# A change to a kernel

A Trainium2 kernel in raw Bass. Each change is traced through the code before it is run; then its result is given, and at the end why.

## The inputs

From the reference program:

~~~python
kernel_name = 'mk_flamingo_gated_d1_seqx_r4_b667d5'
~~~

The reference program's inputs, by name, type and shape:

~~~text
x: float32 [4, 512, 256]
ctx_1024: float32 [4, 1601, 256]
itok_BxS_0_511: int32 [4, 512]
g_xattn: float32 [1]
g_ffn: float32 [1]
L0_xattn_Wq: float32 [256, 256]
L0_xattn_Wkv: float32 [512, 256]
L0_xattn_Wo: float32 [256, 256]
L0_ffn_gate_w: float32 [8, 256]
L0_ffn_w1: float32 [8, 256, 1024]
L0_ffn_b1: float32 [8, 1024]
L0_ffn_w2: float32 [8, 1024, 256]
L0_ffn_b2: float32 [8, 256]
~~~

## The kernel

This version passes the check below. Parts that the changes do not touch are left out, as marked.

~~~python
import itertools
from contextlib import ExitStack, nullcontext
import concourse.bass as bass
from concourse import mybir
P = 128
F32 = mybir.dt.float32
F16 = mybir.dt.float16
BF16 = mybir.dt.bfloat16
I32 = mybir.dt.int32
U8 = mybir.dt.uint8
U32 = mybir.dt.uint32
ALU = mybir.AluOpType
# ... lines 13 to 19 left out
def flamingo_layer(nc, x, ctx_in, seg, g_xattn, g_ffn, Wq, Wkv, Wo, gate_w, w1, b1, w2, b2, out):
    B, S, D = x.shape
    CTX = ctx_in.shape[1]
    E, _, F = w1.shape
# ... lines 24 to 28 left out
    HALF = P // 2
    N_FULL = (B * S * TOP_K + E * (HALF - 1)) // P
    SURE = (B * S * TOP_K - E * HALF) // P
    PAIRS = E // 2
    NL = N_FULL + PAIRS
    JOBS = []
    for f in range(N_FULL):
        JOBS.append((False, f))
        if f % 6 == 0 and 0 < f < SURE:
            JOBS.append((True, f // 6 - 1))
    NT, ALWAYS = len(JOBS), SURE + PAIRS
    EVEN = [SURE // E + (r < SURE % E) for r in range(E)]
    FIRST_AT = [sum(EVEN[0:r]) for r in range(E)]
    assert NT == NL and JOBS.index((True, PAIRS - 1)) == ALWAYS - 4 and JOBS[ALWAYS] == (False, SURE)
    N_TOK = B * S
# ... lines 44 to 51 left out
    XD = D + E
    xd = nc.dram_tensor("tokens_split", (N_TOK, XD), F32).ap()
# ... lines 54 to 61 left out
    xd_v = xd.rearrange("(t p) d -> t p d", p=P)
    xd_comb = xd.rearrange("(t p) d -> p t d", p=P)[:, :, D:XD]
    out_rows = out.rearrange("b s d -> (b s) d")
    out_v = out_rows.rearrange("(t p) d -> t p d", p=P)
    with ExitStack() as ctx:
# ... lines 67 to 205 left out
        slot_odd = sb("slot_odd", [HALF, PAIRS], I32)
        slot_row = over(1740, NL).bitcast(I32)
# ... lines 208 to 212 left out
        xg = [sel0[:, XD * i:XD * i + XD] for i in range(4)]
        xg16 = [g[:, 0:D].bitcast(F16) for g in xg]
        xT = [sel0_16[:, 2176 + 512 * i:2688 + 512 * i].rearrange("p (a c) -> p a c", a=4) for i in range(2)]
        y_sb = [sel3[:, 256 * i:256 * i + 256] for i in range(4)]
# ... lines 217 to 247 left out
        names = """unused x_in0 x_in1 x_in2 x_in3 seg_in wkv_in ctx_in0 ctx_in1 wraw_in small_in w_in0 w_in1 consts cast_consts
# ... lines 249 to 256 left out
            rt shifts_ok rt_exp comb_ok rt_ps row_ps row_ok pad_hot_ok pad_ps pad_ok span_ps span_ok from_ps from_ok prev_ok tables list_ps tile_ps tile_ok prev_ps comb_in
            half_tables rows_ps
            slot_w_ok gathered0 gathered1 gathered2 gathered3 xT_ps xT_ok xT_in0 xT_in1 h_ps silu_ok hhi_ok hlo_ok y_half y_ps y_low_ok y_sum_ok y_ok scattered out_done""".split()
        s = {n: sem(n) for n in names}
        block = ctx.enter_context(nc.Block(no_gpsimd_drain=True))
        def wait(eng, name, value):
            if not isinstance(value, int) or value > 0:
                eng.wait_ge(s[name], value)
# ... lines 265 to 273 left out
        def expert_steps(step, lead, lag):
            for q in range(-lead, NT + lag):
                step(q, q % 4, lambda d: 0 <= q + d < NT)
# ... lines 277 to 288 left out
        def is_pair(q):
            return JOBS[q][0]
        def list_column(q):
            pair, n = JOBS[q]
            return N_FULL + n if pair else n
        def weight_column(q, i):
            return list_column(q) + i * PAIRS
        def scatters_ahead(q):
            return q + sum(pair for pair, _ in JOBS[0:max(q, 0)])
        def rows_of_half(i):
            return slice(HALF * i, HALF * i + HALF)
        def tile_count(eng):
            return eng.value_load(tiles_i[0:1, 0:1], min_val=SURE, max_val=N_FULL)
        def filled(eng, tiles, q):
            return eng.If(tiles > JOBS[q][1]) if q >= ALWAYS else nullcontext()
        def expert_at(eng, q):
            n = JOBS[q][1]
            return eng.value_load(tile_e[0:1, n:n + 1], min_val=0, max_val=E - 1)
        def expert_in_pair(eng, q, i):
            rank = 2 * JOBS[q][1] + i
# ... lines 309 to 314 left out
        def at(v):
            return slice(v, v + 1) if isinstance(v, int) else bass.ds(v, 1)
        def spread_mid(ap, n):
            return ap.rearrange("p (o c) -> p o c", o=1).to_broadcast([P, n, ap.shape[1]])
        def place(v):
            return w_parts[:, at(v), :, :].rearrange("p u a c -> p (u a c)").bitcast(F32)
        def part(v, a):
            return w_parts[:, at(v), a, :].rearrange("p u c -> p (u c)")
# ... lines 323 to 332 left out
        def weights_in(eng, t):
            e, k = t // 2, t % 2
            rows = (w1_rows, w2_rows)[k]
# ... lines 336 to 338 left out
            eng.dma_start(dst, rows[e * n:e * n + n, :].rearrange("(k p) n -> p k n", p=P)).then_inc(s[f"w_in{k}"], 16)
        @block.sync
        def _(sp):
# ... lines 342 to 350 left out
            def chunk(n, done, src, dst):
                sp.dma_start(ctx_g, ctx_rows[bass.ds(src, P), :]).then_inc(s["g_ctx"], 16)
                sp.wait_ge(s["g_kv"], n + 1)
                sp.dma_start(kv_all[bass.ds(dst, P), :], kv_g).then_inc(s["g_stored"], 16)
                wait(sp, "g_stored", done * 16 + 16)
                sp.sem_inc(s["unused"], 1)
            general = flag(sp)
            with sp.If(general > 0):
                with sp.Fori(0, B) as b:
# ... lines 360 to 363 left out
                    for i in range(WIN - 1):
                        sp.dma_start(kv_all[bass.ds(b * CTX_ROWS + (CTX + i), 1), :], kv_g[P - 1:P, :])\
                            .then_inc(s["g_stored"], 16)
                    wait(sp, "g_stored", b * (16 * (CHUNKS + WIN)) + 16 * (CHUNKS + WIN))
# ... lines 368 to 402 left out
            sp.wait_ge(s["rt"], RT_LIST)
            tiles = tile_count(sp)
            def tokens_turned(q):
                with filled(sp, tiles, q):
                    sp.wait_ge(s[f"gathered{q % 4}"], 16 * (q // 4 + 1))
                    wait(sp, "h_ps", q * 2 - 2)
# ... lines 409 to 415 left out
            wait(sp, "scattered", tiles * 16 + E * 16)
            sp.sem_inc(s["unused"], 1)
        @block.gpsimd
        def _(pool):
# ... lines 420 to 438 left out
            def first_norms(n, some):
                pool.wait_ge(s["aggr1"], some.stop)
                pool.tensor_scalar(rstd1[:, some], mv1[:, some, 1], EPS, None, ALU.add).then_inc(s["var1"], 1)
# ... lines 442 to 447 left out
            first_norms(1, slice(0, TPB))
# ... lines 449 to 457 left out
            def norms(u, n):
                some, i = slice(u % 4, u % 4 + n), norm_call(u)
                wait(pool, "x2_ok", u + n - 4)
                if u < LATE:
                    pool.wait_ge(s["squared"], u + n)
                    pool.tensor_scalar(var2[:, 0:n], mv2[:, some, 1], X_SCALE ** -2 / D ** 3, X_SCALE ** -2 * EPS,
                                       ALU.mult, ALU.add).then_inc(s["var2_ok"], 1)
                else:
                    pool.wait_ge(s["aggr2"], u + n - LATE)
                    pool.tensor_scalar(var2[:, 0:n], mv2[:, some, 1], EPS, X_SCALE ** -2, ALU.add, ALU.mult)\
                        .then_inc(s["var2_ok"], 1)
                pool.wait_ge(s["var2_ok"], i + 1)
                pool.tensor_tensor(rstd2[:, some], var2[:, 0:n], half[:, 0:n], ALU.pow).then_inc(s["rstd2_ok"], 1)
                if u == T - 1:
                    return
                pool.wait_ge(s["rstd2_ok"], i + 1)
                for c in range(some.start, some.stop):
                    last = pool.tensor_scalar(shift2[:, c:c + 1], mv2[:, c:c + 1, 0], rstd2[:, c:c + 1],
                                              -1.0 / D if u < LATE else -1.0, ALU.mult, ALU.mult)
                last.then_inc(s["shift2_ok"], 1)
            def gather(first, last):
                with pool.If(general < 1):
                    for u in range(first, last):
                        if u % TPB == 0:
                            pool.wait_ge(s[f"kv_out{u // TPB}"], 16)
                        wait(pool, "aT_ps", u - SLOTS + 1)
                        pool.indirect_dma_start(slot(u).rearrange("p j c -> p (j c)"), None, kv_near[u // TPB],
                                                bass.IndirectOffsetOnAxis(win_near[:, u:u + 1], 0))\
                            .then_inc(s[f"sel_in{u % SLOTS}"], 16)
                with pool.Else():
                    for u in range(first, last):
                        wait(pool, "aT_ps", u - SLOTS + 1)
                        pool.indirect_dma_start(slot(u).rearrange("p j c -> p (j c)"), None, kv_all,
                                                bass.IndirectOffsetOnAxis(win_all[:, u:u + 1], 0))\
                            .then_inc(s[f"sel_in{u % SLOTS}"], 16)
            def remainder(u):
                pool.wait_ge(s["x2hi_ok"], u + 1)
                pool.tensor_tensor(split_at(u)[:, D:2 * D], x2[:, u % 2, :], split_at(u)[:, 0:D], ALU.subtract)\
                    .then_inc(s["xsplit_ok"], 1)
            def shifts(some, found):
                pool.wait_ge(s["rt"], found)
                first = r_m8[:, some, 0:1].to_broadcast([P, some.stop - some.start, E])
                pool.tensor_tensor(r_tmp[:, some, :], logit[:, some, :], first, ALU.subtract).then_inc(s["shifts_ok"], 1)
            gather(0, TPB)
            first_norms(2, slice(TPB, T))
            for t in range(T - 1):
                if t >= 1:
                    values(t - 1)
                if t >= 4 and t % 2 == 0:
                    norms(t - 4, 2)
                if 0 < t < 3:
                    gather(t + 3, t + 4)
                elif t == 3:
                    gather(6, 8)
                elif 3 < t < T - 4:
                    gather(t + 4, t + 5)
                if 4 <= t < T - 2:
                    remainder(t - 4)
            values(T - 2)
            remainder(T - 6)
            norms(T - 4, 1)
            remainder(T - 5)
            norms(T - 3, 1)
            remainder(T - 4)
            norms(T - 2, 1)
            remainder(T - 3)
            shifts(slice(0, SEEN), RT_SEEN)
            norms(T - 1, 1)
            remainder(T - 2)
            remainder(T - 1)
            shifts(slice(SEEN, T), RT_TOP)
            pool.wait_ge(s["rt_exp"], 2)
            pool.wait_ge(s["rt"], RT_CUM)
            late = slice(SEEN, T)
            pool.tensor_scalar(r_p[:, late, :], r_ex[:, late, :], gate2[:, 0:1], None, ALU.mult).then_inc(s["comb_ok"], 1)
            pool.wait_ge(s["comb_ok"], 1)
            pool.tensor_tensor(r_p[:, late, :], r_p[:, late, :], r_m16[:, late, :], ALU.mult).then_inc(s["comb_ok"], 1)
            pool.wait_ge(s["rt"], RT_INVERSE)
            pool.wait_ge(s["comb_ok"], 2)
            pool.tensor_tensor(r_comb[:, late, :], r_p[:, late, :], inverse(late), ALU.mult).then_inc(s["comb_ok"], 1)
            for n in range(3):
                pool.wait_ge(s[f"xd_out{n}"], 16 * ((T - n + 2) // 3))
            pool.wait_ge(s["comb_in"], 32)
            pool.wait_ge(s["rt"], RT_SLOT)
            tiles = []
            def moe(q, k, live):
                if live(1):
                    if q == -1:
                        pool.wait_ge(s["rt"], RT_LIST)
                        tiles.append(tile_count(pool))
                    with filled(pool, tiles[0] if tiles else None, q + 1):
                        column = list_column(q + 1)
                        if is_pair(q + 1):
                            e = [expert_in_pair(pool, q + 1, i) for i in range(2)]
                            turned(pool, q + 1)
                            for i in range(2):
                                product = pool.tensor_tensor(slot_w[:, at(weight_column(q + 1, i))],
                                                             xg[(k + 1) % 4][:, bass.ds(e[i] + D, 1)],
                                                             valid[:, at(column)], ALU.mult)
                            product.then_inc(s["slot_w_ok"], 1)
                        else:
                            e = expert_at(pool, q + 1)
                            turned(pool, q + 1)
                            pool.tensor_tensor(slot_w[:, at(column)], xg[(k + 1) % 4][:, bass.ds(e + D, 1)],
                                               valid[:, at(column)], ALU.mult).then_inc(s["slot_w_ok"], 1)
                if live(4):
                    with filled(pool, tiles[0] if tiles else None, q + 4):
                        if q + 4 == JOBS.index((True, 0)):
                            pool.wait_ge(s["rt"], RT_HALF)
                        wait(pool, "slot_w_ok", q + 1)
                        pool.indirect_dma_start(xg[k], None, xd,
                                                bass.IndirectOffsetOnAxis(slot_row[:, at(list_column(q + 4))], 0))\
                            .then_inc(s[f"gathered{k}"], 16)
                if live(-1):
                    if q == 1:
# ... lines 573 to 579 stand in the diff
                            pool.indirect_dma_start(out_rows, bass.IndirectOffsetOnAxis(even, 0), y[0:HALF, :], None,
                                                    compute_op=ALU.add).then_inc(s["scattered"], 16)
                            pool.wait_ge(s["scattered"], scatters_ahead(q - 1) * 16 + 16)
                            pool.indirect_dma_start(out_rows, bass.IndirectOffsetOnAxis(slot_odd[:, at(m)], 0),
                                                    y[HALF:P, :], None, compute_op=ALU.add).then_inc(s["scattered"], 16)
                        else:
                            pool.indirect_dma_start(out_rows, bass.IndirectOffsetOnAxis(slot_row[:, at(column)], 0),
                                                    y, None, compute_op=ALU.add).then_inc(s["scattered"], 16)
            expert_steps(moe, 4, 1)
            wait(pool, "scattered", tiles[0] * 16 + E * 16)
            pool.sem_inc(s["unused"], 1)
        @block.scalar
        def _(act):
            act.dma_start(ctx0[:, 0, :], ctx_first[:, 0, :]).then_inc(s["ctx_in0"], 16)
            act.dma_start(xs[:, 0:TPB, :], x_v[:, 0:TPB, :]).then_inc(s["x_in0"], 16)
            act.dma_start(xs[:, TPB:2 * TPB, :], x_v[:, TPB:2 * TPB, :]).then_inc(s["x_in1"], 16)
            act.dma_start(gates[:, 0:1], g_xattn.rearrange("(o n) -> o n", o=1).to_broadcast([P, 1]))\
                .then_inc(s["small_in"], 16)
            act.dma_start(gates[:, 1:2], g_ffn.rearrange("(o n) -> o n", o=1).to_broadcast([P, 1]))\
                .then_inc(s["small_in"], 16)
            act.dma_start(b1_raw, b1.rearrange("e (c p) -> (e c) p", p=P)).then_inc(s["small_in"], 16)
            act.dma_start(b2_raw, b2.rearrange("e (c p) -> (e c) p", p=P)).then_inc(s["small_in"], 16)
            act.dma_start(gate_raw, gate_w).then_inc(s["small_in"], 16)
            act.wait_ge(s["ctxT_ps"], 1)
            act.activation(ctxT[:, 0, :, :].rearrange("p k c -> p (k c)"), ps[:, 0, 0:256], ACT.Copy)\
                .then_inc(s["ctxT_ok"], 1)
            act.wait_ge(s["wkvT_ps"], 1)
            act.activation(WkvT[:, 0, :], ps[:, 2, :], ACT.Copy).then_inc(s["wkvT_ok0"], 1)
            general = flag(act)
            def chunk(n):
                act.wait_ge(s["g_ctxT_ps"], n + 1)
                act.activation(ctxT_g.rearrange("p k c -> p (k c)"), ps[:, 6, 0:256], ACT.Copy).then_inc(s["g_ctxT"], 1)
                act.wait_ge(s["g_kv_ps"], n + 1)
                act.activation(kv_g, ps[:, 5, :], ACT.Copy).then_inc(s["g_kv"], 1)
            with act.If(general > 0):
                with act.Fori(0, B * (CHUNKS + 1)) as n:
                    chunk(n)
            def keys_values(b):
                act.wait_ge(s["kv_ps"], b + 1)
                act.activation(kv_sb[:, b, :], kv_bank[b], ACT.Copy).then_inc(s["kv_ok"], 1)
            keys_values(0)
            def first_x(u):
                act.wait_ge(s["shift1_ok"], 1 if u < TPB else 2)
                wait(act, "xnT_ps", u - 1)
                wait(act, "squared", u - 5)
                act.activation(xn[:, u % 2, :], xs[:, u, :], ACT.Identity, scale=rstd1[:, u:u + 1],
                               bias=shift1[:, u:u + 1]).then_inc(s["xn_ok"], 1)
            def first_turned(u):
                act.wait_ge(s["xnT_ps"], u + 1)
                wait(act, "q_ps", u)
                act.activation(xnT[:, :, :].rearrange("p k c -> p (k c)"), ps_t[:, 0:256], ACT.Copy)\
                    .then_inc(s["xnT_ok"], 1)
            def exponentials(t):
                act.wait_ge(s["shifted"], t + 1)
                act.activation(weight[t % 2].rearrange("p j h -> p (j h)"),
                               score[t % 2].rearrange("p j h -> p (j h)"), ACT.Exp,
                               scale=float(HD) ** -0.5).then_inc(s["exped"], 1)
            def attended(u):
                act.wait_ge(s["aT_ps"], u + 1)
                wait(act, "o_ps", u)
                act.activation(aT[:, :, :].rearrange("p k c -> p (k c)"), ps_a[:, 0:256], ACT.Copy)\
                    .then_inc(s["aT_ok"], 1)
            def squares(u):
                n = u % 2
                act.wait_ge(s["x1_ok"], u + 1)
                act.wait_ge(s["xnT_ps"], min(u + 5, T))
                act.activation(xn[:, n, :], xs[:, u, :], ACT.Square, scale=-float(D), bias=mv2[:, u % 4, 0:1],
                               accum_out=mv2[:, u % 4, 1:2]).then_inc(s["squared"], 1)
            def second_x(u):
                n, c = u % 2, u % 4
                act.wait_ge(s["shift2_ok"], norm_call(u) + 1)
                wait(act, "x2T_ps", u - 1)
                wait(act, "xsplit_ok", u - 1)
                act.activation(x2[:, n, :], xs[:, u, :], ACT.Identity, scale=rstd2[:, c:c + 1],
                               bias=shift2[:, c:c + 1]).then_inc(s["x2_ok"], 1)
            def first_half(u):
                if u < T - 1:
                    act.wait_ge(s["x2_ok"], u + 1)
                else:
                    act.wait_ge(s["x2_last"], 1)
                if u < T - 3:
                    wait(act, f"xd_out{u % 3}", 16 * (u // 3))
                act.activation(split_at(u)[:, 0:D], x2[:, u % 2, :], ACT.Copy).then_inc(s["x2hi_ok"], 1)
            def token_out(u):
                act.wait_ge(s["xsplit_ok"], u + 1)
                act.dma_start(xd_v[u][:, 0:D], split_at(u).bitcast(F32)).then_inc(s[f"xd_out{u % 3}"], 16)
            def second_turned(u):
                act.wait_ge(s["x2T_ps"], u + 1)
                wait(act, "logit_ps", u if u < LATE else u - 1)
                act.activation(x2T_at(u).rearrange("p k c -> p (k c)"), turned_at(u), ACT.Copy).then_inc(s["x2T_ok"], 1)
            def logits_kept(u):
                act.wait_ge(s["logit_ps"], u + 1)
                act.activation(logit[:, u, :], logits_at(u), ACT.Copy, scale=1.0 / X_SCALE).then_inc(s["logit_ok"], 1)
# ... lines 673 to 741 left out
            exponentials_of(slice(0, SEEN), 1)
# ... lines 743 to 748 left out
            act.wait_ge(s["rt"], RT_COMB)
            act.dma_start(xd_comb[:, 0:SEEN, :], r_comb[:, 0:SEEN, :]).then_inc(s["comb_in"], 16)
            exponentials_of(slice(SEEN, T), 2)
# ... lines 752 to 768 left out
            def split_weights(u):
                raw, to = unit_places(act, places, u)
                wait(act, "w_lo_ok", u - 1)
                act.activation(part(to, 0), place(raw), ACT.Copy, scale=W_SCALE).then_inc(s["w_hi_ok"], 1)
            act.wait_ge(s["rt"], RT_ORDER)
# ... lines 774 to 784 left out
            def rows_scaled(t):
                with filled(act, tiles, t):
                    if is_pair(t):
                        act.wait_ge(s["rows_ps"], JOBS[t][1] + 1)
                    else:
                        act.wait_ge(s["y_sum_ok"], t + 1)
                    act.wait_ge(s["slot_w_ok"], t + 1)
                    wait(act, "scattered", scatters_ahead(t - 3) * 16)
                    if is_pair(t):
                        for i in range(2):
                            rows = rows_of_half(i)
                            scaled = act.activation(y_sb[t % 4][rows, :], ps_rows[rows, :], ACT.Copy,
                                                    scale=slot_w[rows, at(weight_column(t, i))])
                        scaled.then_inc(s["y_ok"], 1)
                    else:
                        act.activation(y_sb[t % 4], y_low[t % 2], ACT.Copy, scale=slot_w[:, at(list_column(t))])                            .then_inc(s["y_ok"], 1)
            def moe(q, k, live):
                if live(-2) and q >= ALWAYS:
                    rows_scaled(q - 2)
                if live(0):
                    n = k % 2
                    with filled(act, tiles, q):
                        if is_pair(q):
                            experts, wide = [expert_in_pair(act, q, i) for i in range(2)], HALF
                        else:
                            experts, wide = [expert_at(act, q)], P
                        biases = [b1T[:, bass.ds(e * FC, FC)] for e in experts]
                        for c in range(FC):
                            if c % 4 == 0:
                                act.wait_ge(s["h_ps"], q * 2 + (c // 4 + 1))
                                wait(act, "hlo_ok", q * 2 - 4 + (c // 4 + 1))
                            for i, own in enumerate(biases):
                                cols = slice(c * P + i * wide, c * P + i * wide + wide)
# ... lines 818 to 820 left out
                if live(-2) and q < ALWAYS:
# ... lines 822 to 829 left out
            act.wait_ge(s["rt"], RT_LIST)
            tiles = tile_count(act)
            expert_steps(moe, 2, 2)
        @block.tensor
        def _(pe):
# ... lines 835 to 880 left out
            for o in range(2):
                for c in range(KC):
                    at = c * D + o * P
                    pe.transpose(ps[:, 6, at:at + P], wq_raw[:, o, c * P:c * P + P], ident[:, :])
                    mm = pe.transpose(ps[:, 7, at:at + P], wo_raw[:, o, c * P:c * P + P], ident[:, :])
            mm.then_inc(s["wT_ps"], 1)
            def query(u):
# ... lines 888 to 890 left out
                wait(pe, "kprod", u - 1)
# ... lines 892 to 894 left out
            def first_turn(u):
                pe.wait_ge(s["xn_ok"], u + 1)
                wait(pe, "xnT_ok", u)
# ... lines 898 to 900 left out
            def values(u):
                wait(pe, "aT_ok", u)
# ... lines 903 to 911 left out
            def outputs(u):
                pe.wait_ge(s["aT_ok"], u + 1)
                wait(pe, "x1_ok", u)
# ... lines 915 to 917 left out
            def second_turn(u):
# ... lines 919 to 922 left out
                if u < LATE:
                    wait(pe, "logit_ok", u)
# ... lines 925 to 996 left out
            pe.wait_ge(s["rt"], RT_CUM)
# ... lines 998 to 1006 left out
            pe.wait_ge(s["rt"], RT_FIRST)
# ... lines 1008 to 1022 left out
            pe.wait_ge(s["rt"], RT_ROWS)
            rows_into_list(0, 8)
            spin(4)
            pe.wait_ge(s["rt"], RT_ROWS + 1)
# ... lines 1027 to 1032 left out
            pe.wait_ge(s["rt"], RT_ROWS + 2)
            rows_into_list(16, 24)
            spin(2)
            pe.wait_ge(s["rt"], RT_ROWS + 3)
            rows_into_list(24, 2 * T).then_inc(s["list_ps"], 1)
            spin(72)
            pe.wait_ge(s["rt"], RT_LIST)
            tiles = tile_count(pe)
# ... lines 1041 to 1050 left out
            def weights_byte(unit, part, column):
                return ((unit * 2 + part) * UC + column) * 2
            def places(first, low, top, constants):
                registers = []
                for constant, start in constants:
                    register = pe.alloc_register(f"place_{next(place_names)}")
                    pe.reg_add(register, first, constant + start)
                    registers.append(register)
# ... lines 1059 to 1062 left out
            def weights_at(spot, n):
                return w_bytes[:, bass.ds(spot, n * 2)].bitcast(F16)
# ... lines 1065 to 1067 left out
            def down_places(q, firsts, c):
                if is_pair(q):
# ... lines 1070 to 1072 left out
            def up_first(q):
                if is_pair(q):
                    return [block_byte(pair_of[i], 0, E) for i in range(2)]
                return [block_byte(before_of[register(JOBS[q][1])], 0, E)]
            def down_first(q):
                if is_pair(q):
                    return [block_byte(pair_of[i], 1, E) for i in range(1, 3)]
                return [block_byte(expert_of[register(JOBS[q][1])], 0, E - 1)]
            def up_chunk(q, c, spots):
                n, wide = q % 2, HALF if is_pair(q) else P
                for side, own in enumerate(spots):
                    to, products = slice(c * P + side * wide, c * P + side * wide + wide), []
# ... lines 1085 to 1106 left out
            def pair_down_chunk(q, c, spots):
                n = q % 2
                for side, own in enumerate(spots):
                    rows = slice(c * P + side * HALF, c * P + side * HALF + HALF)
                    for j in range(KC):
                        sides = ps_y[n][:, j * D:j * D + D].rearrange("p (a r) -> p a r", a=2)
                        sides = sides[:, :, side * HALF:side * HALF + HALF]
                        pe.matmul(sides, weights_at(own[2 * j], P), h_both[n][:, :, rows],
                                  start=(c == 0 and j == 0 and side == 0), stop=False)
                        mm = pe.matmul(sides[:, 0, :], weights_at(own[2 * j + 1], P), h_hi[n][:, rows], start=False,
# ... lines 1117 to 1121 left out
            def down_chunk(q, c, spots):
                (pair_down_chunk if is_pair(q) else full_down_chunk)(q, c, spots)
            def pair_rows(q):
                m = JOBS[q][1]
                pe.wait_ge(s["y_sum_ok"], q + 1)
                if m > 0:
                    pe.wait_ge(s["y_ok"], JOBS.index((True, m - 1)) + 1)
# ... lines 1129 to 1131 left out
            def first_tokens(q):
                pe.wait_ge(s[f"gathered{q}"], 16)
# ... lines 1134 to 1139 left out
            def registers_for(f):
                n, some = register(f), slice(f, min(f + 4, N_FULL))
# ... lines 1142 to 1144 left out
            def weights_ready(q, units):
                pair, n = JOBS[q]
# ... lines 1147 to 1150 left out
            def moe(q, k, live):
                if q == -2:
                    registers_for(0)
                    first_place.append(up_first(0))
                    first_tokens(0)
                if q == 0:
                    pe.wait_ge(s["rt"], RT_PREV)
# ... lines 1158 to 1166 left out
                if q + 1 >= ALWAYS:
                    with filled(pe, tiles, q - 1):
                        first = down_first(q - 1)
                        pe.wait_ge(s["hlo_ok"], q * 2)
                        wait(pe, "y_sum_ok", q - 2)
                        for c in range(FC):
                            down_chunk(q - 1, c, down_places(q - 1, first, c))
                    if live(1):
                        with filled(pe, tiles, q + 1):
# ... lines 1176 to 1179 left out
                else:
# ... lines 1181 to 1183 left out
                    if live(1):
# ... lines 1185 to 1187 left out
                    if live(-1):
# ... lines 1189 to 1192 left out
                        wait(pe, "y_sum_ok", q - 2)
                    for c in range(FC):
                        if c % 4 == 0:
                            wait(pe, "hlo_ok", q * 2 - 1 + c // 4)
                        if q == -1 and c == 5:
                            first_tokens(1)
                        up_spots = up_places(up_at, c) if live(1) else None
                        down_spots = down_places(q - 1, down_at, c) if live(-1) else None
                        if live(1):
                            up_chunk(q + 1, c, up_spots)
                        if live(-1):
                            down_chunk(q - 1, c, down_spots)
                        if c == 3 and live(-2) and is_pair(q - 2):
                            pair_rows(q - 2)
                if q + 2 < NT:
                    pair, n = JOBS[q + 2]
                    if pair:
                        pe.reg_load(pair_of, order_i[0:1, 2 * n:2 * n + 3])
                    elif 0 < n < spare_at and n % 4 == 0:
                        if n == 4:
                            pe.wait_ge(s["rt"], RT_PLACES)
# ... lines 1214 to 1216 left out
            expert_steps(moe, 2, 1)
        @block.vector
        def _(dve):
# ... lines 1220 to 1228 left out
            v.tensor_scalar(steps[:, :], iota[:, 0:T], float(P), float(HALF), ALU.mult, ALU.add)\
# ... lines 1230 to 1236 left out
            v.tensor_scalar(e_row[:, :], ones16[0:E, :], tok_f[0:E, 0:1], -1.0, ALU.mult, ALU.add)\
                .then_inc(s["cast_consts"], 1)
            v.tensor_scalar(row16[:, :], ones16[:, 0:E], tok_f[:, 0:1], -1.0, ALU.mult, ALU.add)\
# ... lines 1240 to 1249 left out
            v.tensor_scalar(win_f[:, :], segt[:, :], float(1 - WIN), 0.0, ALU.add, ALU.max).then_inc(s["segt_ok"], 1)
            dve.wait_ge(s["segt_ok"], 2)
            v.tensor_scalar(win_near[:, :], win_f[:, :], float(P - WIN), None, ALU.min)
            for b in range(B):
                last = v.tensor_scalar(win_all[:, TPB * b:TPB * b + TPB], win_f[:, TPB * b:TPB * b + TPB],
                                       float(CTX - 1), float(b * CTX_ROWS), ALU.min, ALU.add)
# ... lines 1256 to 1273 left out
            def step(t):
                now, added = tiles_in(t, 0, -2)
                c, n = t % SLOTS, t % 2
                if now:
# ... lines 1278 to 1284 left out
                    v.tensor_reduce(score[n], keys.rearrange("p j (h d) -> p j h d", d=HD), AX_X, ALU.add)\
# ... lines 1286 to 1288 left out
                    v.tensor_tensor(score[n], score[n], m, ALU.add).then_inc(s["masked"], 1)
# ... lines 1290 to 1297 left out
                if now:
                    dve.wait_ge(s["exped"], t + 1)
                    wait(dve, "v_ok", t - 1)
                    v.tensor_reduce(den[:, :], weight[n].rearrange("p j h -> p h j"), AX_X, ALU.add)\
# ... lines 1302 to 1309 left out
            def residual(u):
# ... lines 1311 to 1314 left out
                if u < LATE:
                    wait(dve, "shift2_ok", norm_call(u - 4) + 1 if u >= 4 else 0)
                    v.scalar_tensor_tensor(out=row, in0=ps_o[:, 0:D], scalar=tanh_g[:, 0:1], in1=row, op0=ALU.mult,
                                           op1=ALU.add, accum_out=mv2[:, u % 4, 0:1]).then_inc(s["x1_ok"], 1)
                else:
                    v.scalar_tensor_tensor(out=row, in0=ps_o[:, 0:D], scalar=tanh_g[:, 0:1], in1=row,
                                           op0=ALU.mult, op1=ALU.add).then_inc(s["x1_ok"], 1)
                    dve.wait_ge(s["x1_ok"], u + 1)
                    v.bn_stats(st2[:, :], row).then_inc(s["stats2"], 1)
            def second_moments(u):
                dve.wait_ge(s["stats2"], u + 1 - LATE)
                wait(dve, "shift2_ok", norm_call(u - 4) + 1)
# ... lines 1327 to 1339 left out
            def link(ins):
                done[0] += 1
                ins.then_inc(s["rt"], 1)
                dve.wait_ge(s["rt"], done[0])
# ... lines 1344 to 1354 left out
            def chosen(some):
# ... lines 1356 to 1359 left out
                link(v.tensor_tensor(r_m16[:, some, :], r_oh[:, 0, some, :], r_oh[:, 1, some, :], ALU.add))
# ... lines 1361 to 1368 left out
            early, late = slice(0, SEEN), slice(SEEN, T)
# ... lines 1370 to 1376 left out
            link(v.tensor_reduce(r_sum[:, early], r_ex[:, early, :], AX_X, ALU.add))
# ... lines 1378 to 1385 left out
            link(v.tensor_tensor_scan(r_cum[:, :, :].rearrange("p e t -> p (e t)"), r_go[:, :, :].rearrange("p e t -> p (e t)"),
                                      r_members, 0.0, ALU.mult, ALU.add))
            assert done[0] == RT_CUM
            dve.wait_ge(s["rt_exp"], 2)
            link(v.tensor_reduce(r_sum[:, late], r_ex[:, late, :], AX_X, ALU.add))
# ... lines 1391 to 1395 left out
            link(v.tensor_reduce(r_tf[:, :], r_full[:, :, :], AX_X, ALU.add))
# ... lines 1397 to 1400 left out
            link(v.tensor_reduce(r_rank[:, :], r_more[:, :, :], AX_X, ALU.add))
            link(v.tensor_tensor(r_more[:, :, :], r_more[:, :, :], spread_mid(r_tf[:, :], E), ALU.mult))
            link(v.tensor_reduce(r_first[:, :], r_more[:, :, :], AX_X, ALU.add))
            assert done[0] == RT_FIRST
            base = ps_base.rearrange("p (t e) -> p t e", e=E)
            link(v.tensor_tensor(r_end[:, :], r_first[:, :], r_tf[:, :], ALU.add))
# ... lines 1407 to 1411 left out
            v.scalar_tensor_tensor(out=r_from[:, :, :], in0=spread_mid(r_first[:, :], T), scalar=float(P), in1=base,
                                   op0=ALU.mult, op1=ALU.add)
            link(v.scalar_tensor_tensor(out=r_over[:, :, :], in0=spread_mid(r_hop[:, :], T), scalar=float(N_FULL),
                                        in1=r_over[:, :, :], op0=ALU.add, op1=ALU.mult))
            link(v.scalar_tensor_tensor(out=r_from[:, :, :], in0=r_over[:, :, :], scalar=float(P), in1=r_from[:, :, :],
                                        op0=ALU.mult, op1=ALU.add))
# ... lines 1418 to 1420 left out
            with nc.allow_low_precision(reason="one whole number below 8192 and zeros"):
                link(v.tensor_reduce(r_slot[:, :, :], r_at[:, :, :, :], AX_X, ALU.add))
# ... lines 1423 to 1426 left out
            link(v.scalar_tensor_tensor(out=r_row[:, :], in0=tile_of, scalar=-float(P), in1=slots,
                                        op0=ALU.mult, op1=ALU.add))
# ... lines 1429 to 1432 left out
            def count(ins):
                done[0] += 1
                ins.then_inc(s["rt"], 1)
# ... lines 1436 to 1439 left out
            halves_of = [slice(T // 2 * h, T // 2 * h + T // 2) for h in range(2)]
# ... lines 1441 to 1443 left out
            for h in range(2):
                dve.wait_ge(s["rt"], RT_HOT + 1 + h)
# ... lines 1446 to 1462 left out
            with nc.allow_low_precision(reason="one small whole number and zeros"):
                link(v.tensor_reduce(order_i[:, 1:E + 1], r_by[:, :, :], AX_X, ALU.add))
# ... lines 1465 to 1471 left out
            link(v.tensor_tensor(l_full, l_full, l_tile[:, 0:N_FULL], ALU.add))
            link(v.scalar_tensor_tensor(out=l_full, in0=listed, scalar=0.5, in1=l_full, op0=ALU.is_lt, op1=ALU.mult))
            link(v.scalar_tensor_tensor(out=slot_row[:, 0:N_FULL], in0=listed, scalar=-1.0, in1=l_full,
                                        op0=ALU.add, op1=ALU.add))
# ... lines 1476 to 1479 left out
            assert done[0] == RT_LIST
# ... lines 1481 to 1485 left out
            def half_list():
                listed = ps_list[:, N_FULL + 1:NL + 1]
                for i in range(2):
                    rows = rows_of_half(i)
                    pads, known = (ps_half[rows, E * n:E * n + E].rearrange("p (m i) -> p i m", i=2)[:, i, :] for n in range(2))
                    link(v.scalar_tensor_tensor(out=h_pad[rows, :], in0=known, scalar=0.5,
                                                in1=tok_f[rows, 0:1].to_broadcast([HALF, PAIRS]),
                                                op0=ALU.is_lt, op1=ALU.mult))
                    link(v.tensor_tensor(h_pad[rows, :], h_pad[rows, :], pads, ALU.add))
                link(v.scalar_tensor_tensor(out=h_pad[:, :], in0=listed, scalar=0.5, in1=h_pad[:, :],
                                            op0=ALU.is_lt, op1=ALU.mult))
                link(v.scalar_tensor_tensor(out=slot_row[:, N_FULL:NL], in0=listed, scalar=-1.0, in1=h_pad[:, :],
                                            op0=ALU.add, op1=ALU.add))
                link(v.tensor_copy(slot_odd[:, :], slot_row[HALF:P, N_FULL:NL]))
                assert done[0] == RT_HALF
            def experts_above():
                link(v.tensor_scalar(r_key[:, :], r_rank[:, :], -1.0, None, ALU.add))
# ... lines 1503 to 1505 left out
                link(v.tensor_reduce(r_prev[:, :], r_by[:, :, :], AX_X, ALU.add))
# ... lines 1507 to 1515 left out
            tiles = tile_count(dve)
            expert_of = [dve.alloc_register(f"own_expert_{n}") for n in range(4)]
            def halves(q, n, h):
                cols = slice(512 * h, 512 * h + 512)
                dve.wait_ge(s["silu_ok"], q * FC + 4 * (h + 1))
                wait(dve, "y_ps" if h else "y_half", q - 1)
# ... lines 1522 to 1525 left out
            def moe(q, k, live):
# ... lines 1527 to 1535 left out
                if live(0):
                    with filled(dve, tiles, q):
# ... lines 1538 to 1540 left out
                if q + 1 >= ALWAYS:
                    if live(-1):
                        rows_out(q, k, m)
                if live(1):
                    with filled(dve, tiles, q + 1):
                        halves(q + 1, m, 0)
                if q + 1 < ALWAYS and live(-1):
                    (pair_out if is_pair(q - 1) else rows_out)(q, k, m)
            def rows_out(q, k, m):
                with filled(dve, tiles, q - 1):
                    t, f = q - 1, JOBS[q - 1][1]
                    if f % 4 == 0:
                        some = slice(f, min(f + 4, N_FULL))
                        dve.reg_load(expert_of[0:some.stop - f], tile_e[0:1, some])
                    own = b2_rows[:, bass.ds(dve.snap(expert_of[f % 4], min_val=0, max_val=E - 1) * D, D)]
                    dve.wait_ge(s["y_ps"], q)
                    wait(dve, "y_ok", q - 2)
                    if t == 0:
                        dve.wait_ge(s["b2_in"], 16)
                    v.scalar_tensor_tensor(out=y_low[m], in0=own, scalar=H_SCALE * W_SCALE, in1=ps_y[m][:, D:2 * D],
                                           op0=ALU.mult, op1=ALU.add).then_inc(s["y_low_ok"], 1)
                    wait(dve, "y_low_ok", q)
                    v.tensor_tensor(y_low[m], ps_y[m][:, 0:D], y_low[m], ALU.add).then_inc(s["y_sum_ok"], 1)
            def pair_out(q, k, m):
                sides = ps_y[m].rearrange("p (j a r) -> p a j r", j=KC, a=2)
                own = [b2T[:, bass.ds(expert_in_pair(dve, q - 1, i) * KC, KC)].rearrange("p (j o) -> p j o", o=1)
                       .to_broadcast([P, KC, HALF]) for i in range(2)]
                dve.wait_ge(s["y_ps"], q)
                wait(dve, "y_ok", q - 2)
                for i in range(2):
                    rows = rows_of_half(i)
                    low = v.scalar_tensor_tensor(out=y_turn[m][:, :, rows], in0=own[i], scalar=H_SCALE * W_SCALE,
                                                 in1=sides[:, 1, :, rows], op0=ALU.mult, op1=ALU.add)
                low.then_inc(s["y_low_ok"], 1)
                wait(dve, "y_low_ok", q)
                v.tensor_tensor(y_turn[m], sides[:, 0, :, :], y_turn[m], ALU.add).then_inc(s["y_sum_ok"], 1)
            expert_steps(moe, 2, 1)
RT_SEEN, RT_COMB = 2, 8
RT_TOP, RT_CUM, RT_INVERSE, RT_FIRST, RT_HOT, RT_ROWS, RT_ORDER = 10, 13, 15, 22, 30, 35, 41
RT_SLOT, RT_LIST, RT_PREV, RT_PLACES, RT_HALF = 45, 47, 51, 52, 59
# ... lines 1581 to 1583 left out
def kernel(**inputs):
# ... lines 1585 to 1590 left out
    for name in _INS:
        a = _np.ascontiguousarray(inputs[name])
        arrays[f"in_{name}"] = a
        args.append(nc.dram_tensor(f"in_{name}", a.shape, _mybir.dt.from_np(a.dtype), kind="ExternalInput").ap())
    shape = inputs["x"].shape
    args.append(nc.dram_tensor("out_0", shape, _mybir.dt.float32, kind="ExternalOutput").ap())
# ... lines 1597 to 1599 left out
~~~

## The check

Each version is built for the chip and then run in the instruction-level simulator with its race detector on. The run must end, and the outputs must be finite and agree with the reference within bounds. A version can fail by a data race, a semaphore race, a deadlock, NaN or inf, wrong values, a read of memory that it has not written, or a refusal by the build. The simulator fills memory that was never written with NaN and refuses most reads of bytes that still belong to an earlier tile. The race detector takes semaphore waits and drains, with what follows from them, as order. Queue order serves between TensorE's matmuls and transposes, except in the row-tile case below; on another engine it does not order a compute instruction's write after an earlier compute instruction's read, whatever the distance. It also counts as data races, when nothing orders them, two engines on one PSUM bank and 32-partition quadrant, reads included; two matmuls from different row tiles of one tiling mode into one bank and quadrant; and two Pool instructions in which different Q7 cores both read or both write the same 16 partitions, the cores being counted from each operand's start partition. A wait on an engine's compute instruction covers its earlier compute instructions. Most reads of SBUF or PSUM bytes last written under another tensor's name are refused, padding included.

## Change 1, to the kernel above

~~~diff
--- before.py
+++ after.py
@@ -573,7 +573,7 @@
                         pool.wait_ge(s["out_in"], 16 * T)
                     with filled(pool, tiles[0] if tiles else None, q - 1):
                         y, column = y_sb[(k + 3) % 4], list_column(q - 1)
-                        wait(pool, "scattered", scatters_ahead(q - 1) * 16)
+                        wait(pool, "scattered", scatters_ahead(q - 1) * 16 - 16)
                         pool.wait_ge(s["y_ok"], q)
                         if is_pair(q - 1):
                             even, m = slot_row[0:HALF, at(column)], JOBS[q - 1][1]
~~~

### Trace

1. The diff has one hunk, in Pool's `moe`, on the scatter of job q-1. The wait on `scattered` goes from `scatters_ahead(q - 1) * 16` to that value minus 16. It touches semaphore `scattered`, DRAM tensor `out` through `out_rows`, and the `y_sb` slots that the scatters read. No shape, index, bank or allocation changes.

2. Meaning of the count. `scatters_ahead(q)` returns q plus the number of pair jobs in `JOBS[0:q]`. A full job issues one scatter and a pair job two, each with `.then_inc(s["scattered"], 16)`. So the old value for job t was exactly 16 times the scatters issued before it: everything earlier had landed. The new value leaves the last one out.

3. First trips.
   - q=1, t=0: the count is 0, the argument is -16. `wait` only calls `wait_ge` when `value > 0`, so nothing is emitted. The old argument 0 emitted nothing either. `out_in` at 16*T protects the initial contents of `out`. Scatter 0 is issued.
   - q=2, t=1: the count is 1, the argument is 0, nothing is emitted. The old code waited for 16. Scatter 1 is issued after `y_ok` >= 2 only.
   - q=3, t=2: the argument is 16, where it was 32.

4. Does something else order scatter 1 after scatter 0? Between them Pool executes the slot weight product and a gather. Those wait on `xT_in1` (through `turned`, not printed) and `slot_w_ok`, neither of which a scatter raises. `y_ok` >= 2 comes from ACT's scaling of job 1. There ACT runs `wait(act, "scattered", scatters_ahead(t - 3) * 16)`; for t=1 `scatters_ahead(-2)` is -2, so no wait. ACT's own job 1 depends on `y_sum_ok`, and DVE's `rows_out` waits on `y_ps` and `y_ok`. No path leads back to completion of scatter 0.

5. Does Pool's queue order the two DMAs? The Trainium skill's DMA page says two DMAs on the same engine or queue are not ordered, and that an accumulating DMA reads its destination and writes it later with nothing holding the bytes; the earlier DMA's semaphore must be waited for. Both scatters use `compute_op=ALU.add` on `out_rows`, so both read and write that tensor.

6. Can their rows be the same? Within one expert's tiles real tokens are distinct, but with TOP_K copies of each token sorted by expert, one token turns up in tiles of different experts. Tiles of neighbouring experts are adjacent jobs wherever one expert ends and the next starts, and pad slots are given real rows too (`listed` below 0.5 picks `l_full`). Destination rows come from data, so nothing static separates two jobs. Accesses to `out` by adjacent scatters are unordered, and at an expert boundary they really can name one row.

7. Middle trip with a pair. With SURE above 6, job 7 is the first pair: `scatters_ahead(7)` is 7, so the wait before its even half is 96, where scatters 0 to 6 amount to 112. Scatter 6 may be in flight. The odd half still waits for 7*16+16 = 128, which covers scatters 0 to 6 and the even half. Job 8 has count 9 and waits for 128 where 144 is issued, so the odd half may still be adding. The same overlap occurs at each job.

8. Semaphore side. At t=2 the wait for 16 stands while scatters 0 and 1 both raise `scattered`. Partial increments of the two can add up to 16 with neither landed; the Trainium skill's DMA page warns of exactly this for two DMAs sharing a semaphore. ACT's waits for job t-4 slots of `y_sb` get the same weakness: at t=4 it waits for 16 and could be let through before scatter 0 has finished reading `y_sb[0]`. This is a second fault, a semaphore race, but its first wait comes after scatter 1 has been issued.

9. Last trip and end. `wait(pool, "scattered", tiles[0] * 16 + E * 16)` and the same wait on sync ask for all increments: `tiles` full scatters plus 2 per pair, 2*PAIRS = E. That total is unchanged, so nothing hangs and no early end occurs. Lower thresholds cannot deadlock.

10. Weighing. The first unordered pair is scatter 1 against scatter 0 on `out`, an accumulate against an accumulate in DRAM with no wait at all between them. The ambiguous wait on `scattered` follows at job 2 and is the rival report. Lost additions would give wrong values, but a detector speaks earlier. The forecast is a data race on `out`.

Verdict before the run: it fails with a data race (chance of passing: 4 in 100).

### Result

The version failed with a semaphore race.

~~~text
SemaphoreRace: Pool (I-928) waits for semaphore $239 scattered >= 16, which can be met by Pool (I-879) (incremented it to 16) and also by Pool (I-904) (incremented it to 32): on hardware the wait may pass after either.
~~~

## Why change 1 failed

Another version passed the same check. Against the failing version:

~~~diff
--- before.py
+++ after.py
@@ -540,12 +540,25 @@
             pool.wait_ge(s["comb_in"], 32)
             pool.wait_ge(s["rt"], RT_SLOT)
             tiles = []
+            def tokens_gathered(q):
+                if q == JOBS.index((True, 0)):
+                    pool.wait_ge(s["rt"], RT_HALF)
+                wait(pool, "slot_w_ok", q - 3)
+                pool.indirect_dma_start(xg[q % 4], None, xd,
+                                        bass.IndirectOffsetOnAxis(slot_row[:, at(list_column(q))], 0))\
+                    .then_inc(s[f"gathered{q % 4}"], 16)
+            def scattered_to(q, rows, column, n):
+                wait(pool, "scattered", n * 16)
+                pool.wait_ge(s["y_ok"], q + 1)
+                pool.indirect_dma_start(out_rows, bass.IndirectOffsetOnAxis(column, 0), y_sb[q % 4][rows, :], None,
+                                        compute_op=ALU.add).then_inc(s["scattered"], 16)
+            for q in range(4):
+                tokens_gathered(q)
+            pool.wait_ge(s["rt"], RT_LIST)
+            tiles = tile_count(pool)
             def moe(q, k, live):
                 if live(1):
-                    if q == -1:
-                        pool.wait_ge(s["rt"], RT_LIST)
-                        tiles.append(tile_count(pool))
-                    with filled(pool, tiles[0] if tiles else None, q + 1):
+                    with filled(pool, tiles, q + 1):
                         column = list_column(q + 1)
                         if is_pair(q + 1):
                             e = [expert_in_pair(pool, q + 1, i) for i in range(2)]
@@ -560,33 +573,19 @@
                             turned(pool, q + 1)
                             pool.tensor_tensor(slot_w[:, at(column)], xg[(k + 1) % 4][:, bass.ds(e + D, 1)],
                                                valid[:, at(column)], ALU.mult).then_inc(s["slot_w_ok"], 1)
-                if live(4):
-                    with filled(pool, tiles[0] if tiles else None, q + 4):
-                        if q + 4 == JOBS.index((True, 0)):
-                            pool.wait_ge(s["rt"], RT_HALF)
-                        wait(pool, "slot_w_ok", q + 1)
-                        pool.indirect_dma_start(xg[k], None, xd,
-                                                bass.IndirectOffsetOnAxis(slot_row[:, at(list_column(q + 4))], 0))\
-                            .then_inc(s[f"gathered{k}"], 16)
+                if live(5):
+                    with filled(pool, tiles, q + 5):
+                        tokens_gathered(q + 5)
+                if live(-2) and is_pair(q - 2):
+                    scattered_to(q - 2, slice(HALF, P), slot_odd[:, at(JOBS[q - 2][1])], scatters_ahead(q - 2) + 1)
                 if live(-1):
                     if q == 1:
                         pool.wait_ge(s["out_in"], 16 * T)
-                    with filled(pool, tiles[0] if tiles else None, q - 1):
-                        y, column = y_sb[(k + 3) % 4], list_column(q - 1)
-                        wait(pool, "scattered", scatters_ahead(q - 1) * 16 - 16)
-                        pool.wait_ge(s["y_ok"], q)
-                        if is_pair(q - 1):
-                            even, m = slot_row[0:HALF, at(column)], JOBS[q - 1][1]
-                            pool.indirect_dma_start(out_rows, bass.IndirectOffsetOnAxis(even, 0), y[0:HALF, :], None,
-                                                    compute_op=ALU.add).then_inc(s["scattered"], 16)
-                            pool.wait_ge(s["scattered"], scatters_ahead(q - 1) * 16 + 16)
-                            pool.indirect_dma_start(out_rows, bass.IndirectOffsetOnAxis(slot_odd[:, at(m)], 0),
-                                                    y[HALF:P, :], None, compute_op=ALU.add).then_inc(s["scattered"], 16)
-                        else:
-                            pool.indirect_dma_start(out_rows, bass.IndirectOffsetOnAxis(slot_row[:, at(column)], 0),
-                                                    y, None, compute_op=ALU.add).then_inc(s["scattered"], 16)
-            expert_steps(moe, 4, 1)
-            wait(pool, "scattered", tiles[0] * 16 + E * 16)
+                    with filled(pool, tiles, q - 1):
+                        rows = slice(0, HALF if is_pair(q - 1) else P)
+                        scattered_to(q - 1, rows, slot_row[rows, at(list_column(q - 1))], scatters_ahead(q - 1))
+            expert_steps(moe, 1, 1)
+            wait(pool, "scattered", tiles * 16 + E * 16)
             pool.sem_inc(s["unused"], 1)
         @block.scalar
         def _(act):
~~~

For every job after job 0, `wait(pool, "scattered", scatters_ahead(q - 1) * 16 - 16)` leaves the newest scatter uncounted. Jobs 0 and 1 ask for -16 and 0. `wait` emits neither, so scatter 1 is issued with scatter 0 possibly in flight. Job 2 has two scatters ahead and asks for 32 - 16 = 16: the message's wait. The two increments named, to 16 and to 32, are those of scatters 0 and 1, the first two on `scattered`; nothing orders them, so either may bring the count to 16.

The deciding rule is in the message: a wait must not be meetable by an increment it did not count, unless that increment is ordered after the wait or after the increments it counted. The Trainium skill's DMA page gives the physical side: DMAs in flight on one semaphore can fill its count with engine increments before the earlier one has landed.

In the passing version `scattered_to` has `wait(pool, "scattered", n * 16)` with `scatters_ahead(q - 1)`, and with `scatters_ahead(q - 2) + 1` for a pair's odd half. Each scatter is issued only after all earlier ones, so each threshold has one possible source. That is a cure.

A chip can be harmed (not run): the same page says an accumulate's write can be lost beside another accumulate on the same bytes, and jobs of different experts may share a token's row. ACT's `y_sb` reuse wait is weakened as well.

The trace in hindsight. Step 10 went wrong: "The first unordered pair is scatter 1 against scatter 0 on `out`". It took access to one tensor for overlap of rows. Step 6 had already said that real tokens within one expert's tiles are distinct. The assert on `JOBS.index((True, PAIRS - 1))` needs 6 * PAIRS < SURE, so SURE exceeds 3E and an expert averages over three full tiles. Jobs 0 and 1 therefore likely belong to one expert and share no real row; a collision depends on data, while the ambiguous wait at job 2 stands on every schedule. Step 8 found that wait and its arithmetic, but was ranked second.

Why no data race was reported before it, the message does not say. Step 6's claim that pads take real rows is not settled by the printed lines. Step 7's "The same overlap occurs at each job" holds from job 1 on: job 0 has no scatter before it, and a pair's odd half, as the step says, keeps its full wait.

The second fault named, unordered accumulates into `out`, is absent from the passing version, where each scatter waits for all before it. ACT's wait is sound there for the same reason.

To carry over. When a wait that serialises DMAs on one shared semaphore is lowered by one DMA's increment, find the first wait still emitted and list the increments that can meet it. Rank that certain ambiguity above a DRAM overlap that depends on runtime row indices.
